# A change to a kernel

A Trainium2 kernel in raw Bass. Each change is traced through the code before it is run; then its result is given, and at the end why.

## The inputs

From the reference program:

~~~python
kernel_name = 'mk_gps_d2_gnn_r16_2d9c27'
~~~

The reference program's inputs, by name, type and shape:

~~~text
x: float32 [625, 1024]
src: int32 [20625]
dst: int32 [20625]
edge_type_8: int32 [20625]
L0_gnn_weight: float32 [8, 1024, 1024]
L0_gnn_root: float32 [1024, 1024]
L0_gnn_bias: float32 [1024]
L0_gnn_w_gate: float32 [2048, 1024]
L0_gnn_b_gate: float32 [1024]
L0_mix_W_qkv: float32 [3072, 1024]
L0_mix_b_qkv: float32 [3072]
L0_mix_W_proj: float32 [1024, 1024]
L0_mix_b_proj: float32 [1024]
L0_mix_proj_mat: float32 [64, 64]
L0_ffn_ln_g: float32 [1024]
L0_ffn_ln_b: float32 [1024]
L0_ffn_w1: float32 [256, 1024]
L0_ffn_w2: float32 [1024, 256]
L1_gnn_W: float32 [1024, 1024]
L1_gnn_b: float32 [1024]
L1_mix_Wq: float32 [1024, 1024]
L1_mix_bq: float32 [1024]
L1_mix_Wk: float32 [1024, 1024]
L1_mix_bk: float32 [1024]
L1_mix_Wv: float32 [1024, 1024]
L1_mix_bv: float32 [1024]
L1_mix_Wo: float32 [1024, 1024]
L1_mix_bo: float32 [1024]
L1_mix_P: float32 [64, 64]
L1_ffn_Wg_s: float32 [128, 1024]
L1_ffn_Wu_s: float32 [128, 1024]
L1_ffn_Wd_s: float32 [1024, 128]
L1_ffn_Wg: float32 [8, 128, 1024]
L1_ffn_Wu: float32 [8, 128, 1024]
L1_ffn_Wd: float32 [8, 1024, 128]
L1_ffn_Wr: float32 [8, 1024]
L1_ffn_rb: float32 [8]
~~~

## The kernel

This version passes the check below. Parts that the changes do not touch are left out, as marked.

~~~python
import itertools
import numpy as np
import concourse.bass as bass
from concourse import mybir
from concourse.alu_op_type import AluOpType as ALU
F32 = mybir.dt.float32
F32R = mybir.dt.float32r
F16 = mybir.dt.float16
BF16 = mybir.dt.bfloat16
I32 = mybir.dt.int32
I16 = mybir.dt.int16
U16 = mybir.dt.uint16
ACT = mybir.ActivationFunctionType
AX = mybir.AxisListType
NODES, D = 625, 1024
P, T = 125, 5
KT = D // 128
# ... lines 18 to 38 left out
NST = 4
NSL = 8
B_PRE0, B_PROJ0, B_PRE1, B_PROJ1, NBIAS = 0, 10, 12, 20, 22
def build(nc, a, out):
    PE, DVE, ALE, POOL, SP = nc.tensor, nc.vector, nc.scalar, nc.gpsimd, nc.sync
    sems = {}
    def S(name):
        if name not in sems:
            sems[name] = nc.alloc_semaphore(name)
        return sems[name]
# ... lines 49 to 54 left out
    def at(name, shape, dt, offset):
        return nc.alloc_sbuf_tensor_at(name, shape, dt, offset=offset)
    R_STREAM = region(NST * 2048 + 2 * NSL * 2048)
    R_XT = region(2 * KT * NP2 * 4)
    R_A = region(50176)
    R_XN = region(2 * T * D * 2)
    R_NAT = region(T * D * 4)
    R_RING = region(T * 2048)
    R_EXTRA = region(20480)
    R_CONST = region(6144)
    R_SMALL = region(2560)
    R_KV = region(1184)
    w_stage = at("w_stage", [128, NST, 512], F32, R_STREAM)
    w_hi = at("w_hi", [128, NSL, 512], F32R, R_STREAM + NST * 2048)
    w_lo = at("w_lo", [128, NSL, 512], F32R, R_STREAM + NST * 2048 + NSL * 2048)
    xt_hi = at("xt_hi", [128, KT, NP2], F32R, R_XT)
    xt_lo = at("xt_lo", [128, KT, NP2], F32R, R_XT + KT * NP2 * 4)
    xn_hi = at("xn_hi", [P, T, D], F16, R_XN)
    xn_lo = at("xn_lo", [P, T, D], F16, R_XN + T * D * 2)
    nat = at("nat", [P, T, D], F32, R_NAT)
    ring = at("ring", [P, T, 512], F32, R_RING)
    ps = nc.alloc_psum_tensor("ps", [128, 8, 512], F32)
    cpl = [R_CONST]
    def const(name, shape, dt):
        o = cpl[0]
        n = int(np.prod(shape[1:])) * mybir.dt.size(dt)
        cpl[0] += n + (-n) % 32
        assert cpl[0] <= R_CONST + 6144
        return at(name, shape, dt, o)
    ident = const("ident", [128, 128], F32)
    ident16 = const("ident16", [128, 128], BF16)
    iota1_16 = const("iota1_16", [128, NP2], F16)
    ones16 = const("ones16", [128, 128], F16)
    ones = const("ones", [128, 128], F32)
    ones_b = const("ones_b", [128, 1], BF16)
    zero = const("zero", [128, 1], F32)
    R_EARLY = cpl[0]
    iota_i = const("iota_i", [128, NP2], I16)
    iota16 = const("iota16", [128, NP2], F16)
    ltri = const("ltri", [128, 128], F32)
    spl = [R_SMALL]
    def small(name, shape, dt):
        o = spl[0]
        n = int(np.prod(shape[1:])) * mybir.dt.size(dt)
        spl[0] += n + (-n) % 32
        assert spl[0] <= R_SMALL + 2560, name
        return at(name, shape, dt, o)
    stats = small("stats", [P, T, 2, 6], F32)
    mv = small("mv", [P, T, 2], F32)
    va = small("va", [P, T], F32)
# ... lines 105 to 111 stand in the diff
    rgam = small("rgam", [128, 2], F32)
    qcur = small("qcur", [128, 1], I32)
    qcand = small("qcand", [128, 1], I32)
    q_rank, q_cand, q_took, q_top, q_part = (
        small(n, [128, 1], F32) for n in ("q_rank", "q_cand", "q_took", "q_top", "q_part"))
    qs = small("qs", [128, 1], F32)
    p_iota = small("p_iota", [128, 1], F32)
    p_iota_i = small("p_iota_i", [128, 1], I32)
    qrs = small("qrs", [128, 1], F32)
    pre = nc.dram_tensor("pre", [G_PRE0, T, P, 512], F32, kind="Internal").ap()
    ao_dram = nc.dram_tensor("ao_dram", [P, T, D], F32, kind="Internal").ap()
    lanes = {"pe": PE, "dve": DVE, "act": ALE}
    phase_no = [0]
    def meet():
        phase_no[0] += 1
        for n, e in lanes.items():
            e.drain().then_inc(S("ph_" + n), 1)
        for n, e in lanes.items():
            for o in lanes:
                if o != n:
                    e.wait_ge(S("ph_" + o), phase_no[0])
    seq = {}
    def nxt(name, by=1):
        seq[name] = seq.get(name, 0) + by
        return seq[name]
    def sig(ins, name):
        ins.then_inc(S(name), 1)
        return (name, nxt(name))
    def dma(dst, src, name, eng=None):
        (eng or ALE).dma_start(dst, src).then_inc(S(name), 16)
        return (name, nxt(name, 16))
    def dma_after(mark, dst, src, name):
        ALE.wait_ge(S(mark[0]), mark[1])
        return dma(dst, src, name)
    def wait(eng, *marks):
        for name, v in marks:
            eng.wait_ge(S(name), v)
    stream = a["stream"]
    def load_chunk(c, q, shift=0):
        SP.wait_ge(S("split_done"), c + 1)
        SP.dma_start(w_stage[:, q % NST, :],
                     stream[bass.ds(c + shift, 1)].rearrange("a p f -> p (a f)")).then_inc(S(f"landed{q % NST}"), 16)
# ... lines 154 to 158 left out
    AHEAD = NST + NSL - 2
    C_REL, C_PROJ, C_GATE, C_L1 = 80, 208, 224, 240
    L1_ORDER = (2, 4, 6, 3, 5, 7, 0, 1)
    def load_x(eng, m):
        eng.dma_start(nat[:, m, :], a["x"][m * P:(m + 1) * P, :]).then_inc(S(f"ld_x{m}"), 16)
# ... lines 164 to 167 left out
    for c in range(NST):
        load_chunk(c, c)
    for c in range(NST, NSL):
        load_chunk(c, c)
    for nm, dst in (("src", ed_src), ("dst", ed_dst), ("typ", ed_typ)):
        SP.dma_start(dst[:], a[nm].rearrange("(p c) -> p c", c=EC)).then_inc(S("ld_edges"), 16)
    SP.wait_ge(S("bd_zero"), 1)
    for i in range(2):
        SP.dma_start(bd[64 * i:64 * i + 64, 64 * i:64 * i + 64], a["pm0"]).then_inc(S("ld_bd"), 16)
    load_rounds(NSL, C_REL)
    for c in range(C_REL, C_REL + AHEAD):
        load_chunk(c, c % NSL, KT * G_PROJ)
    POOL.iota(iota_i[:], pattern=[[1, NP2]], base=0, channel_multiplier=0)
    POOL.iota(p_iota_i[:], pattern=[[0, 1]], base=0, channel_multiplier=1)
    POOL.memset(ident[:], 0.0)
    POOL.memset(ones[:], 1.0)
    POOL.memset(zero[:], 0.0)
    POOL.drain()
    POOL.affine_select(out=ident[:], in_=ident[:], compare_op=ALU.not_equal, fill=1.0, base=0,
                       pattern=[[-1, 128]], channel_multiplier=1)
    POOL.affine_select(out=ltri[:], in_=ones[:], compare_op=ALU.is_gt, fill=0.0, base=0,
                       pattern=[[1, 128]], channel_multiplier=-1)
    POOL.drain().then_inc(S("consts"), 1)
    POOL.sem_inc(S("split_done"), NST)
    POOL.wait_ge(S("ld_x2"), 16)
    for m in (3, 4):
        load_x(POOL, m)
    def split_chunk(c, q, turn):
        POOL.wait_ge(S(f"landed{q % NST}"), 16 * turn)
        POOL.wait_ge(S("w_used"), c + 1)
        POOL.tensor_tensor(w_hi[:, q, :], w_stage[:, q % NST, :], zero[:].to_broadcast([128, 512]),
                           ALU.add).then_inc(S("hi_done"), 1)
        POOL.wait_ge(S("hi_done"), c + 1)
        POOL.tensor_tensor(w_lo[:, q, :], w_stage[:, q % NST, :], w_hi[:, q, :].bitcast(F32),
                           ALU.subtract).then_inc(S("split_done"), 1)
    def split_rounds(first, last):
        with POOL.Fori(first // NSL, last // NSL) as i:
            for q in range(NSL):
                split_chunk(i * NSL + q, q, 2 * i + q // NST + 1)
    C_HAND, C_BACK = 32, 86
    def split_low(c, q):
        POOL.wait_ge(S("hi_done"), c + 1)
        POOL.tensor_tensor(w_lo[:, q, :], w_stage[:, q % NST, :], w_hi[:, q, :].bitcast(F32),
                           ALU.subtract).then_inc(S("split_done"), 1)
    for c in range(NSL):
        split_low(c, c)
    POOL.wait_ge(S("split_done"), NST + C_BACK)
# ... lines 215 to 221 stand in the diff
        split_chunk(c, c % NSL, c // NST + 1)
    def split_act(c):
        ALE.wait_ge(S(f"landed{c % NST}"), 16 * (c // NST + 1))
        ALE.wait_ge(S("w_used"), c + 1)
        ALE.activation(w_hi[:, c % NSL, :], w_stage[:, c % NST, :], ACT.Copy).then_inc(S("hi_done"), 1)
    def split_dve(c):
        DVE.wait_ge(S("hi_done"), c + 1)
        DVE.tensor_tensor(w_lo[:, c % NSL, :], w_stage[:, c % NST, :], w_hi[:, c % NSL, :].bitcast(F32),
                          ALU.subtract).then_inc(S("split_done"), 1)
    PE.sem_inc(S("w_used"), NSL)
    DVE.wait_ge(S("consts"), 1)
    DVE.tensor_copy(iota16[:], iota_i[:])
    DVE.tensor_scalar(iota1_16[:], iota_i[:], 1.0, None, ALU.add)
    DVE.tensor_copy(p_iota[:], p_iota_i[:])
    DVE.tensor_copy(ident16[:], ident[:])
    DVE.memset(ones16[:], 1.0)
    DVE.memset(ones_b[:], 1.0)
    done = {"chunks": 0, "groups": 0}
    DVE.sem_inc(S("bank_free"), T)
    def stats_tile(src, m, halves_=(0, 1)):
        for h in halves_:
            DVE.bn_stats(stats[:, m, h, :], src[:, m, h * 512:(h + 1) * 512])
    def stats_finish():
        DVE.drain()
        for m in range(T):
            DVE.bn_aggr(mv[:, m, :], stats[:, m, :, :])
        DVE.drain()
        DVE.tensor_scalar(va[:], mv[:, :, 1], 1e-5, None, ALU.add)
        mk = sig(DVE.drain(), "dve_step")
        wait(ALE, mk)
        mk = sig(ALE.activation(t5[:], va[:], ACT.Sqrt), "act_step")
        wait(DVE, mk)
        newton_rsqrt()
    def ln_tile(src, dst, m):
        return DVE.tensor_scalar(dst[:, m, :], src[:, m, :], mv[:, m, 0:1], rs[:, m:m + 1], ALU.subtract, ALU.mult)
    def ln_split(src, dst):
        stats_finish()
        low = {}
        def lower(m):
            b = 2 * (m % 4)
            wait(DVE, high[m])
            for j in range(2):
                t_ = DVE.tensor_tensor(xt_lo[:, 4 * j:4 * j + 4, m * P:(m + 1) * P], bank_view(b + j),
                                       xt_hi[:, 4 * j:4 * j + 4, m * P:(m + 1) * P].bitcast(F32), ALU.subtract)
# ... lines 266 to 287 left out
    def newton_rsqrt():
        DVE.reciprocal(rs[:], t5[:])
        DVE.drain()
        DVE.tensor_tensor(t5[:], rs[:], rs[:], ALU.mult)
# ... lines 292 to 296 left out
        DVE.tensor_tensor(rs[:], rs[:], t5[:], ALU.mult)
# ... lines 298 to 301 left out
    def transpose_split(src, width, nk, hi, lo):
        free = []
        for k in range(nk):
# ... lines 305 to 315 left out
            DVE.tensor_tensor(lo[0:width, k, 0:C1], ps[0:width, b, 0:C1],
                              hi[0:width, k, 0:C1].bitcast(F32), ALU.subtract)
            free.append(sig(DVE.tensor_tensor(lo[0:width, k, C1:NODES], ps[0:width, b + 1, 0:C2],
                                              hi[0:width, k, C1:NODES].bitcast(F32), ALU.subtract), "tr_lo"))
# ... lines 320 to 323 left out
    def dense_pe(g, c0, g0, extra_wait=None, between=None):
        for k in range(KT):
            if extra_wait:
                extra_wait(k)
            PE.wait_ge(S("split_done"), NST + c0 + g * KT + k + 1)
# ... lines 329 to 339 left out
    def dense_pe_rows(g, c0, g0):
        for m in range(T):
            PE.wait_ge(S("bank_free"), (g + g0) * T + m + 1)
            for k in range(KT):
                if m == 0:
                    PE.wait_ge(S("split_done"), NST + c0 + g * KT + k + 1)
# ... lines 346 to 356 left out
    def dense_to_pre(groups, bias0, side):
# ... lines 358 to 362 left out
        def load_bias(g):
            ALE.wait_ge(S("bank_free"), (g + g0) * T + T)
            ALE.dma_start(bias_t[:], a["bias"][bass.ds(g + bias0, 1), :].to_broadcast([P, 512])).then_inc(S("b" + tag), 16)
# ... lines 366 to 390 left out
    def first_stats(m):
        DVE.wait_ge(S(f"ld_x{m}"), 16)
        stats_tile(nat, m)
        DVE.drain()
        DVE.bn_aggr(mv[:, m, :], stats[:, m, :, :])
        DVE.drain()
        DVE.tensor_scalar(va[:, m:m + 1], mv[:, m, 1:2], 1e-5, None, ALU.add)
        DVE.drain().then_inc(S("x_var"), 1)
    def newton_row(m):
        r, t, v_ = rs[:, m:m + 1], t5[:, m:m + 1], va[:, m:m + 1]
# ... lines 401 to 406 left out
        DVE.tensor_scalar(t, t, -0.5, 1.5, ALU.mult, ALU.add)
        DVE.drain()
        DVE.tensor_tensor(r, r, t, ALU.mult)
        DVE.drain()
    def first_norm(m):
        DVE.wait_ge(S("x_dev"), m + 1)
        newton_row(m)
        ln_tile(nat, nat, m).then_inc(S("x_norm"), 1)
    def first_low(m):
        DVE.wait_ge(S("x_hi"), m + 1)
        for j in range(2):
            t_ = DVE.tensor_tensor(xt_lo[:, 4 * j:4 * j + 4, m * P:(m + 1) * P], first_view(m, j),
                                   xt_hi[:, 4 * j:4 * j + 4, m * P:(m + 1) * P].bitcast(F32), ALU.subtract)
        t_.then_inc(S("x_low"), 1)
    def first_dev(m):
        ALE.wait_ge(S("x_var"), m + 1)
        ALE.activation(t5[:, m:m + 1], va[:, m:m + 1], ACT.Sqrt).then_inc(S("x_dev"), 1)
    def first_high(m):
        ALE.wait_ge(S("x_turn"), m + 1)
        for j in range(2):
            t_ = ALE.activation(xt_hi[:, 4 * j:4 * j + 4, m * P:(m + 1) * P], first_view(m, j), ACT.Copy)
        t_.then_inc(S("x_hi"), 1)
    def first_turn(m):
        PE.wait_ge(S("x_norm"), m + 1)
        if m >= 2:
            PE.wait_ge(S("x_low"), m - 1)
        for k in range(KT):
            t_ = PE.transpose(ps[:, first_banks(m)[k // 4], (k % 4) * P:(k % 4 + 1) * P], nat[:, m, k * 128:(k + 1) * 128],
                              ident[0:P, 0:P])
        t_.then_inc(S("x_turn"), 1)
    first_stats(0)
    first_norm(0)
    first_stats(1)
    first_norm(1)
    first_low(0)
    first_stats(2)
    first_low(1)
    first_norm(2)
    first_stats(3)
    first_norm(3)
    first_low(2)
    first_stats(4)
# ... lines 449 to 454 stand in the diff
    split_act(0)
    first_high(1)
    split_act(1)
    first_dev(2)
    for c in (2, 3):
        split_act(c)
    first_dev(3)
    first_high(2)
    for c in (4, 5, 6):
        split_act(c)
    first_dev(4)
    first_high(3)
    split_act(7)
    first_high(4)
    first_turn(0)
    first_turn(1)
    PE.wait_ge(S("x_low"), 2)
    for rows in ((0, 1), (2, 3, 4)):
        if rows[0]:
            PE.wait_ge(S("x_low"), T)
        for k in range(KT):
            PE.wait_ge(S("split_done"), NST + k + 1)
            for m in rows:
                if k == 0:
                    PE.wait_ge(S("bank_free"), m + 1)
                last = three(ps[0:P, m, :], xt_hi[:, k, m * P:(m + 1) * P], xt_lo[:, k, m * P:(m + 1) * P],
                             w_hi[:, k, :], w_lo[:, k, :], k == 0, k == KT - 1)
                if m == T - 1:
                    last.then_inc(S("w_used"), 1)
                elif k == KT - 1:
                    last.then_inc(S("bank_full"), 1)
            if rows[0] == 0 and k in (1, 3, 6):
                first_turn(2 + k // 3)
    for m in range(T):
        mk_xn = sig(ALE.activation(xn_hi[:, m, :], nat[:, m, :], ACT.Copy), "act_step")
    def natural16():
        wait(DVE, mk_xn)
        for m in range(T):
            DVE.tensor_tensor(xn_lo[:, m, :], nat[:, m, :], xn_hi[:, m, :], ALU.subtract)
        DVE.drain()
    NB = 626
    adj = at("adj", [P, NBUCKET * NB], I16, R_A)
# ... lines 497 to 526 left out
    assert r_hot + sc_per * 1248 <= R_NAT + T * D * 4
# ... lines 528 to 534 left out
    def split_low_dve(first, last):
        if first == NSL:
            DVE.wait_ge(S("split_done"), NST + NSL)
        for c in range(first, last):
            split_dve(c)
    def bucket_counts(evacuate):
# ... lines 541 to 560 left out
        for b in (0, half):
            DVE.tensor_tensor(key_hot[:, b:b + half], e_key[:].unsqueeze(1).to_broadcast([P, half, EC]),
                              iota16[0:P, b:b + half].unsqueeze(2).to_broadcast([P, half, EC]), ALU.is_equal)
# ... lines 564 to 574 left out
        DVE.tensor_tensor(b_tot[:], scan[:, :, EC - 1], b_beg[:], ALU.subtract)
# ... lines 576 to 580 left out
    def group_buckets(mk):
# ... lines 582 to 592 left out
        DVE.tensor_tensor(b_cum[:], b_cum[:], b_grp[:], ALU.subtract)
# ... lines 594 to 599 left out
        DVE.tensor_tensor(b_off[:], b_off[:], b_beg[:], ALU.subtract)
# ... lines 601 to 605 left out
    def positions(evacuate):
        DVE.tensor_tensor(scan[:], scan[:], b_off[:].unsqueeze(2).to_broadcast([P, NBUCKET, EC]), ALU.add)
# ... lines 608 to 652 left out
    def scatter_act(c, j):
        ALE.wait_ge(S("sc_hot"), c + 1)
        if not row_on_dve(j):
            ALE.activation(sc_row[j][:], sc_lo[j][:], ACT.Copy, scale=e_row1[:, bass.ds(c, 1)])
        ALE.activation(sc_col[j][:], sc_lo[j][:], ACT.Copy, scale=e_col1[:, bass.ds(c, 1)]).then_inc(S("sc_scaled"), 1)
# ... lines 658 to 701 left out
    def beside(dense, evacuate, load_bias, store):
# ... lines 703 to 713 left out
        for g in range(3):
            load_bias(g)
            for c in range((g + 1) * KT, (g + 2) * KT):
                split_act(c)
            store(g)
        load_bias(3)
        for c in range(C_HAND, C_HAND + 4):
            split_act(c)
        wait(ALE, mk)
        mk_zero = sig(ALE.activation(adj[:].bitcast(F32), zero[0:P, :].to_broadcast([P, NBUCKET * NB // 2]), ACT.Copy), "act_step")
# ... lines 724 to 748 left out
        DVE.wait_ge(S("split_done"), NST + C_HAND)
        evacuate(SC0 - 1)
        for c in range(C_HAND + 4, C_HAND + LEAD):
            split_act(c)
            split_dve(c)
        store(SC0 - 1)
        for i in range(SC_GROUPS):
            load_bias(i + SC0)
            for k in range(KT):
                for j in range(sc_per):
                    scatter_act((i * KT + k) * sc_per + j, j)
                    if j == 2:
                        split_act(C_HAND + LEAD + i * KT + k)
# ... lines 762 to 796 left out
        def chunk_at(h, n):
            c = C_HAND + LEAD + (SC_GROUPS + h) * KT + first_of[h].get(n, C_BACK)
            return c if c < C_BACK else None
# ... lines 800 to 802 left out
        for h in range(HI_GROUPS):
            if h < HI_GROUPS - 1:
                load_bias(h + HI0)
            else:
                r = B_PRE0 + G_PRE0 - 1
                ALE.dma_start(last_pre[:], a["bias"][r:r + 1, :].rearrange("(o g) f -> o g f", o=1).to_broadcast(
                    [P, T, 512])).then_inc(S("st_last"), 16)
            for n in range(per):
                if chunk_at(h, n):
                    split_act(chunk_at(h, n))
# ... lines 813 to 847 left out
    ao = at("ao", [P, T, D], F32, R_A)
    z = at("z", [P, T, D], F32, R_A)
    x1 = at("x1", [P, T, D], F32, R_A + T * D * 4)
    w1 = at("w1", [128, KT, FFN0], F32, R_EXTRA)
    w2 = at("w2", [128, FFN0 // 128, D], F32, R_EXTRA + 8192)
    bias_p = at("bias_proj0", [P, 2, 512], F32, R_EXTRA + 16384)
    lng = at("lng", [P, D], F32, R_EXTRA)
    lnb = at("lnb", [P, D], F32, R_EXTRA + D * 4)
    w1q = at("w1q", [128, KT, FFN0], BF16, R_RING)
    w2q = at("w2q", [128, FFN0 // 128, D], BF16, R_RING + 4096)
    gsum = small("gsum", [128, 2], F32)
# ... lines 859 to 875 left out
    for g in range(2):
        SP.dma_start(nat[:, :, g * 512:(g + 1) * 512], pre[g].rearrange("t p f -> p t f")).then_inc(S(f"ld_u{g}"), 16)
    for c in range(C_REL + AHEAD, C_REL + 2 * NSL):
        load_chunk(c, c % NSL, KT * G_PROJ)
    load_rounds(C_REL + 2 * NSL, C_PROJ - NSL, KT * G_PROJ)
    def sp_late(c):
        if c == C_PROJ - 4:
# ... lines 883 to 885 left out
        if C_PROJ - 3 <= c < C_PROJ + 2:
            m = c - (C_PROJ - 3)
            SP.dma_start(x1[:, m, :], a["x"][m * P:(m + 1) * P, :]).then_inc(S("ld_res"), 16)
        if c == C_PROJ + 2:
            SP.wait_ge(S("mt_ready"), 1 + 16 * REL)
            SP.dma_start(w1[:], a["w1t"]).then_inc(S("ld_w"), 16)
        if c == C_PROJ + 3:
            SP.dma_start(w2[:], a["w2t"]).then_inc(S("ld_w"), 16)
        if c == C_PROJ + 4:
            SP.dma_start(bias_p[:], a["bias"][B_PROJ0:B_PROJ0 + 2, :].rearrange("(o g) f -> o g f", o=1).to_broadcast(
                [P, 2, 512])).then_inc(S("ld_bp"), 16)
        if c in (C_PROJ + 12, C_PROJ + 14):
            g = (c - C_PROJ - 12) // 2
            SP.wait_ge(S("feed_full"), KT)
            SP.dma_start(z[:, :, g * 512:(g + 1) * 512], pre[2 + g].rearrange("t p f -> p t f")).then_inc(S("ld_z"), 16)
        if c == C_GATE + 4:
            SP.wait_ge(S("wq_done"), 2)
            SP.dma_start(lng[:], a["ln_g"].to_broadcast([P, D])).then_inc(S("ld_ln"), 16)
            SP.dma_start(lnb[:], a["ln_b"].to_broadcast([P, D])).then_inc(S("ld_ln"), 16)
    for c in range(C_PROJ - NSL, C_L1 + NSL):
        sp_late(c)
        load_chunk(c, c % NSL, KT * G_PROJ if c < C_PROJ else C_REL - C_PROJ if c < C_GATE else
                   L1_ORDER[0] * KT if c >= C_L1 else 0)
# ... lines 909 to 913 left out
    def counts_split(r):
# ... lines 915 to 918 left out
        DVE.tensor_tensor(a_lo[:].rearrange("p t x -> p (t x)"), n, a_hi[:].rearrange("p t x -> p (t x)"),
                          ALU.subtract).then_inc(S("a_ready"), 1)
# ... lines 921 to 939 left out
    def feed_dve(k, n):
        DVE.wait_ge(S("feed_hi"), n + 1)
        DVE.tensor_tensor(xt_lo[:, k, 0:C1], ps[:, 5 + n % 2, 0:C1], xt_hi[:, k, 0:C1].bitcast(F32), ALU.subtract)
        DVE.tensor_tensor(xt_lo[:, k, C1:NODES], ps[:, 7, 128 * (n % 2):128 * (n % 2) + P],
                          xt_hi[:, k, C1:NODES].bitcast(F32), ALU.subtract).then_inc(S("feed_lo"), 1)
# ... lines 945 to 994 left out
    def relation_pe(r, more):
        PE.wait_ge(S("a0_Dd"), r + 1)
        for i in range(2, 18):
# ... lines 998 to 1003 left out
            for t in range(T):
                agg(xn_hi, a_hi, t, t == 0, False)
            with PE.If(many):
                for t in range(T):
                    agg(xn_hi, a_lo, t, False, False)
                    agg(xn_lo, a_lo, t, False, False)
            for t in range(T):
                t_ = agg(xn_lo, a_hi, t, False, t == T - 1)
            t_.then_inc(S("ag_full"), 1)
        def mean_ready(k):
            PE.wait_ge(S("mt_ready"), 1 + r * 16 + 2 * k + 2)
        def beside_first(k, m):
            if m == T - 1 and k in (1, 4, 6):
                {1: att_pe_a, 4: att_pe_b, 6: att_pe_c}[k](r)
        def beside_second(k, m):
            if m == T - 1 and k == 2:
                att_pe_d(r, more)
            if m == T - 1 and k == 3 and not more:
                PE.wait_ge(S("ld_ao"), 16)
                PE.wait_ge(S("a0_Dd"), REL + 1)
            if m == T - 1 and k >= 3 and not more:
                feed_pe(ao, k - 3, k - 3)
        dense_pe(r * 2, c0, g0, mean_ready, beside_first)
        if more:
            PE.wait_ge(S("a0_Ca"), r + 1)
            PE.wait_ge(S("a0_Cd"), r + 1)
            counts_pe(r + 1)
        dense_pe(r * 2 + 1, c0, g0, None, beside_second)
    PE.wait_ge(S("ld_bd"), 32)
    counts_pe(0)
    with PE.Fori(0, REL - 1) as r:
        relation_pe(r, True)
    with PE.Fori(REL - 1, REL) as r:
        relation_pe(r, False)
    def relation_act(r):
        for i in range(2, 18):
            h0, hn = halves[i % 2]
            j = i - 2
            ALE.wait_ge(S("ag_scaled"), r * 16 + j + 1)
            ALE.activation(xt_hi[:, j // 2, h0:h0 + hn], mtmp[j % 4][:, 0:hn], ACT.Copy).then_inc(S("mt_hi"), 1)
        ALE.wait_ge(S("a0_A"), r + 1)
        ALE.activation(qt[:, 1, 0:C1], ps[:, 6, 0:C1], ACT.Copy).then_inc(S("a0_Aa"), 1)
        ALE.wait_ge(S("a0_Bd"), r + 1)
        fview = qkf[:].rearrange("p i t f -> p (i t) f")
# ... lines 1048 to 1053 stand in the diff
        ALE.dma_start(ao_dram[:, :, bass.ds(r * 128, 128)], qkf[:, 0]).then_inc(S("a0_st"), 16)
        ALE.wait_ge(S("a0_st"), r * 16 + 16)
        ALE.wait_ge(S("st_last"), 16 + 16 * T)
        load_head(ALE, r + 1)
    relation_act(REL - 1)
    ALE.wait_ge(S("va_ready"), 1)
# ... lines 1060 to 1065 stand in the diff
            DVE.wait_ge(S("ag_full"), r * 18 + i + 2)
            DVE.tensor_scalar(rcnt[:, h0:h0 + hn], ps[:, bank, 0:hn], 1.0, None, ALU.max).then_inc(S("ag_free"), 1)
        DVE.wait_ge(S("ag_free"), 3 + r * 18 + 2)
        DVE.reciprocal(rcnt[:, 0:NODES], rcnt[:, 0:NODES]).then_inc(S("rcnt"), 1)
    def att_dve_front(r):
        DVE.wait_ge(S("a0_A"), r + 1)
        DVE.tensor_copy(qt[:, 0, 0:C1], ps[:, 5, 0:C1])
        DVE.tensor_copy(qt[:, :, C1:NODES],
                        ps[:, 7, 0:256].rearrange("p (i n) -> p i n", i=2)[:, :, 0:P]).then_inc(S("a0_Ad"), 1)
        DVE.wait_ge(S("a0_B"), r + 1)
        for i in range(2):
            DVE.tensor_reduce(mx[:, i, 0:8], ps[0:P, 5 + i, :].rearrange("p (t f) -> p t f", f=64), AX.X, ALU.max)
        DVE.tensor_reduce(mx[:, :, 8:10], ps[0:P, 7, 0:256].rearrange("p (i t f) -> p i t f", i=2, f=64), AX.X, ALU.max)
        DVE.drain()
        for i in range(2):
            DVE.tensor_tensor(qkf[:, i, 0:4, :].rearrange("p t (s f) -> p (t s) f", s=2),
                              ps[0:P, 5 + i, :].rearrange("p (t f) -> p t f", f=64),
                              mx[:, i, 0:8].unsqueeze(2).to_broadcast([P, 8, 64]), ALU.subtract)
        DVE.tensor_tensor(qkf[:, :, 4, :].rearrange("p i (s f) -> p i s f", s=2),
                          ps[0:P, 7, 0:256].rearrange("p (i s f) -> p i s f", i=2, f=64),
                          mx[:, :, 8:10].unsqueeze(3).to_broadcast([P, 2, 2, 64]), ALU.subtract).then_inc(S("a0_Bd"), 1)
        DVE.wait_ge(S("a0_C"), r + 1)
        DVE.tensor_copy(qft[:, C1:NODES], ps[:, 6, 0:P])
        for s in range(2):
            h = slice(64 * s, 64 * s + 64)
            DVE.tensor_copy(kv[h, 64 * s:64 * s + 64], ps[h, 6, 128 + 64 * s:192 + 64 * s])
            DVE.tensor_copy(kv[h, 128 + s:129 + s], ps[h, 6, 256:257])
        DVE.drain().then_inc(S("a0_Cd"), 1)
    def att_dve_back(r, heads):
        DVE.wait_ge(S("a0_D"), r + 1)
        parts = ((7, 0, 3), (5, 3, 2))
        for bk, m0, n in parts:
            v_ = ps[0:P, bk, 0:130 * n].rearrange("p (t f) -> p t f", f=130)
            DVE.tensor_scalar(den[:, m0:m0 + n, :], v_[:, :, 128:130], 1e-6, None, ALU.add)
        DVE.drain()
        DVE.reciprocal(den[:], den[:])
        DVE.drain()
        for bk, m0, n in parts:
            v_ = ps[0:P, bk, 0:130 * n].rearrange("p (t f) -> p t f", f=130)
            t_ = DVE.tensor_tensor(heads[:, m0:m0 + n, :].rearrange("p t (s f) -> p t s f", s=2),
                                   v_[:, :, 0:128].rearrange("p t (s f) -> p t s f", s=2),
                                   den[:, m0:m0 + n, :].unsqueeze(3).to_broadcast([P, n, 2, 64]), ALU.mult)
        t_.then_inc(S("a0_Dd"), 1)
    def relation_dve(r, more, early=None):
        DVE.wait_ge(S("rcnt"), r + 1)
        def low(j):
            h0, hn = halves[j % 2]
            DVE.wait_ge(S("mt_hi"), r * 16 + j + 1)
            DVE.tensor_tensor(xt_lo[:, j // 2, h0:h0 + hn], mtmp[j % 4][:, 0:hn],
                              xt_hi[:, j // 2, h0:h0 + hn].bitcast(F32), ALU.subtract).then_inc(S("mt_ready"), 1)
# ... lines 1116 to 1138 left out
        for gg in range(2):
            if gg:
                if more:
                    counts_dve(r + 1)
                    att_dve_back(r, qkf[:, 0])
                else:
                    att_dve_back(r, ao[:, :, 7 * 128:8 * 128])
                    for k in range(5):
                        feed_dve(k, k)
            DVE.wait_ge(S(f"ld_u{gg}"), 16)
            for m in range(T):
                wait_bank(DVE, r * 2 + gg, m, c0, g0)
                u_ = nat[:, m, gg * 512:(gg + 1) * 512]
                DVE.wait_ge(S("bank_free"), (r * 2 + g0) * T + T)
                DVE.tensor_tensor(u_, u_, ps[0:P, m, :], ALU.add).then_inc(S("bank_free"), 1)
    def degrees():
        DVE.tensor_reduce(va[:], relation_counts(REL - 1).rearrange("p (t x) -> p t x", x=NB), AX.X, ALU.add)
        DVE.drain()
        DVE.tensor_scalar(va[:], va[:], 1.0, None, ALU.add)
        DVE.drain().then_inc(S("va_ready"), 1)
    counts_dve(0)
    relation_dve(0, True, last_evacuate)
    with DVE.Fori(1, REL - 1) as r:
        relation_dve(r, True)
    relation_dve(REL - 1, False)
    done["chunks"] += REL * 2 * KT
    done["groups"] += REL * 2
    c0, g0 = done["chunks"], done["groups"]
    c1, g1 = c0 + 2 * KT, g0 + 2
    assert (c0, c1) == (C_PROJ, C_GATE)
    def proj_first(k, m):
        if m == T - 1 and k < 3:
            feed_pe(ao, 5 + k, 5 + k)
    def proj_second(k, m):
        if (k, m) == (0, T - 1):
            PE.wait_ge(S("rgam"), 1)
        if m == T - 1:
            feed_pe(nat, k, KT + k)
    dense_pe(0, c0, g0, lambda k: PE.wait_ge(S("feed_lo"), k + 1), proj_first)
    PE.wait_ge(S("gsum"), 1)
    PE.matmul(ps[:, 7, 504:506], ones[:], gsum[:], start=True, stop=True, skip_group_check=True).then_inc(S("gam"), 1)
    dense_pe(1, c0, g0, None, proj_second)
# ... lines 1181 to 1186 stand in the diff
        ALE.activation(wf, wf, ACT.Copy, scale=rgam[:, i:i + 1], bias=MAGIC).then_inc(S("w_round"), 1)
    for k in range(KT):
        kc = slice(k * 128, (k + 1) * 128)
        feed_act(k, KT + k)
        ALE.activation(nat[:, :, kc], nat[:, :, kc], ACT.Tanh).then_inc(S("tanh"), 1)
        if k < 2:
            w, wq = ((w1, w1q), (w2, w2q))[k]
# ... lines 1194 to 1199 stand in the diff
        feed_dve(k, k)
    DVE.wait_ge(S("ld_w"), 32)
# ... lines 1202 to 1220 stand in the diff
            o = x1[:, m, g * 512:(g + 1) * 512]
            DVE.tensor_tensor(o, o, ps[0:P, m, :], ALU.add).then_inc(S("bank_free"), 1)
# ... lines 1223 to 1231 stand in the diff
    DVE.drain()
    DVE.reciprocal(rgam[:], gam[:])
    DVE.drain().then_inc(S("rgam"), 1)
    for k in range(KT):
        feed_dve(k, KT + k)
        if k < 2:
            DVE.wait_ge(S("w_round"), k + 1)
            wf = (w1, w2)[k][:].rearrange("p k f -> p (k f)")
            DVE.tensor_scalar(wf, wf, MAGIC - 1.0, MAGIC + 1.0, ALU.max, ALU.min).then_inc(S("w_clip"), 1)
        if k >= 1:
            less_xn(k - 1)
# ... lines 1243 to 1251 stand in the diff
        DVE.drain()
        DVE.tensor_tensor(x1[:, :, c], x1[:, :, c], z[:, :, c], ALU.add)
        DVE.drain()
    def gate_evac(g, m):
        c = slice(g * 512, g * 512 + 512)
        wait_bank(DVE, g, m, c1, g1)
        DVE.tensor_tensor(z[:, m, c], nat[:, m, c], ps[0:P, m, :], ALU.mult).then_inc(S("bank_free"), 1)
        DVE.wait_ge(S("bank_free"), (g + g1 + 1) * T + m + 1)
        DVE.tensor_tensor(x1[:, m, c], x1[:, m, c], z[:, m, c], ALU.add)
        DVE.drain()
        stats_tile(x1, m, (g,))
    N_SEG, SEG = 8, 128
    habs = at("habs", [P, T, D], F32, R_XN)
    glabs = at("glabs", [P, T, FFN0], F32, R_XN + 10240)
    cand = {w: at(f"cand{w}", [P, T * w // SEG * 8], F32, R_EXTRA + 16384) for w in (D, FFN0)}
    def candidates(source, name, width, m):
        for j in range(2):
            DVE.wait_ge(S(name), 2 * m + j + 1)
            n = width // SEG // 2
            for i in range(j * n, (j + 1) * n):
                o = (m * 2 * n + i) * 8
                DVE.max(cand[width][:, o:o + 8], source[:, m, i * SEG:(i + 1) * SEG])
    def absolute(source, target, name, width, m):
        for j in range(2):
            c = slice(j * width // 2, (j + 1) * width // 2)
            ALE.activation(target[:, m, c], source[:, m, c], ACT.Abs).then_inc(S(name), 1)
    def norm_var(m):
        DVE.drain()
        DVE.bn_aggr(mv[:, m, :], stats[:, m, :, :])
        DVE.drain()
        DVE.tensor_scalar(va[:, m:m + 1], mv[:, m, 1:2], 1.0 + 1e-5, 1e-10, ALU.mult, ALU.add)
        DVE.drain().then_inc(S("h_var"), 1)
    def norm_rows(m):
        r, t, v_ = rs[:, m:m + 1], t5[:, m:m + 1], va[:, m:m + 1]
        DVE.wait_ge(S("h_dev"), m + 1)
        DVE.reciprocal(r, t)
        DVE.drain()
        DVE.tensor_tensor(t, r, r, ALU.mult)
        DVE.drain()
        DVE.tensor_tensor(t, t, v_, ALU.mult)
        DVE.drain()
# ... lines 1293 to 1295 left out
        DVE.scalar_tensor_tensor(nat[:, m, :], x1[:, m, :], mv[:, m, 0:1], lng[:], ALU.subtract, ALU.mult)
        DVE.drain()
        DVE.scalar_tensor_tensor(nat[:, m, :], nat[:, m, :], r, lnb[:], ALU.mult, ALU.add).then_inc(S("h_norm"), 1)
# ... lines 1299 to 1304 left out
    for m in range(T):
        gate_evac(1, m)
        norm_var(m)
        if m >= 1:
            candidates(habs, "h_abs", D, m - 1)
# ... lines 1310 to 1313 left out
        absolute(nat, habs, "h_abs", D, m)
    candidates(habs, "h_abs", D, T - 1)
    for c in range(C_L1, C_L1 + NSL):
        split_act(c)
    done["chunks"] += 4 * KT
    done["groups"] += 4
    q_top8 = small("q_top8", [P, 8], F32)
    q_hot8 = small("q_hot8", [P, 15, 8], F32)
    q_thr = small("q_thr", [P, 15], F32)
    q_cnt15 = small("q_cnt15", [P, 15], F32)
    q_ok15 = small("q_ok15", [128, 15], F32)
    q_steps = small("q_steps", [128, 3], F32)
    q_halves = small("q_halves", [128, 3], F32)
    q_full = small("q_full", [P, 1], F32)
    q_many = small("q_many", [128, 1], I32)
    q_over = small("q_over", [P, 1], F32)
    q_part7 = small("q_part7", [80, 7], F32)
    ROUNDS = 5
    RANKED = (D, FFN0)
    def find_rank(h, width, rank, beside=None):
# ... lines 1334 to 1393 left out
        DVE.tensor_tensor(q_rank[:], q_rank[:], ps[:, 1, 0:1], ALU.subtract)
        DVE.memset(q_cand[:], 0.0)
        for r in range(4):
# ... lines 1397 to 1400 left out
            DVE.tensor_tensor(q_hot8[:], q_top8[:].unsqueeze(1).to_broadcast([P, 15, 8]),
                              q_thr[:].unsqueeze(2).to_broadcast([P, 15, 8]), ALU.is_ge)
# ... lines 1403 to 1423 left out
    def search_all(h, width, rank):
# ... lines 1425 to 1427 left out
        key_hi = at(tag + "_hi", [P, n], I16, R_XN)
        key_lo = at(tag + "_lo", [P, n], U16, R_XN + 10240)
# ... lines 1430 to 1443 left out
        def count_dve(name, i, keys, beside=None):
            for j, n_ in enumerate(pieces):
                c = slice(starts[j] * 128, (starts[j] + n_) * 128)
                DVE.tensor_scalar(mask[:, c], keys[:, c], q_took[0:P, :], q_cand[0:P, :], ALU.subtract,
# ... lines 1448 to 1472 left out
        def search_dve():
# ... lines 1474 to 1482 left out
            DVE.tensor_tensor(q_rank[:], q_rank[:], ps[:, 1, 0:1], ALU.subtract)
# ... lines 1484 to 1506 left out
    def quant_product(h, hq, width, hqt, product):
        nk = width // 128
        back = {}
        def front(m):
# ... lines 1511 to 1514 left out
            wait(PE, sig(ALE.activation(hq[:, m, :], h[:, m, :], ACT.Copy, bias=-MAGIC), "act_step"))
# ... lines 1516 to 1531 left out
    hq = at("hq", [P, T, D], BF16, R_EXTRA)
    hqt = at("hqt", [128, KT, NODES], BF16, R_XN)
    gl = at("gl", [P, T, FFN0], F32, R_NAT)
    glq = at("glq", [P, T, FFN0], BF16, R_EXTRA)
    glt = at("glt", [128, FFN0 // 128, NODES], BF16, R_XN)
    early = iter(range(C_L1, C_L1 + NSL))
# ... lines 1538 to 1540 left out
    find_rank(nat, D, 3201, split_next)
# ... lines 1542 to 1547 left out
    quant_product(nat, hq, D, hqt, up0)
    for m in range(T):
        wait(ALE, up_marks[m])
        ALE.activation(gl[:, m, :], ps[0:P, m, 0:FFN0], ACT.Gelu, scale=qrs[0:P, :]).then_inc(S("gl_done"), 1)
# ... lines 1552 to 1557 left out
    def round_gl(m):
# ... lines 1559 to 1562 left out
        ALE.activation(glq[:, m, :], gl[:, m, :], ACT.Copy, bias=-MAGIC).then_inc(S("gl_done"), 1)
# ... lines 1564 to 1585 left out
    def down_add(m):
        for h in range(2):
            DVE.wait_ge(S("down_full"), 2 * m + h + 1)
            o = x1[:, m, h * 512:(h + 1) * 512]
            DVE.scalar_tensor_tensor(o, ps[0:P, down_bank(m) + h, :], qrs[0:P, :], o, ALU.mult,
                                     ALU.add).then_inc(S("down_free"), 1)
    def down_var(m):
        DVE.drain()
        stats_tile(x1, m)
        DVE.drain()
        DVE.bn_aggr(mv[:, m, :], stats[:, m, :, :])
        DVE.drain()
        DVE.tensor_scalar(va[:, m:m + 1], mv[:, m, 1:2], 1e-5, None, ALU.add)
# ... lines 1599 to 1605 left out
    def again_norm(m):
# ... lines 1607 to 1610 left out
        ln_tile(x1, nat, m).then_inc(S("x_norm"), 1)
# ... lines 1612 to 1616 left out
    def again_low(m):
        DVE.wait_ge(S("x_hi"), T + m + 1)
        for j in range(2):
            t_ = DVE.tensor_tensor(xt_lo[:, 4 * j:4 * j + 4, m * P:(m + 1) * P], again_view(m, j),
                                   xt_hi[:, 4 * j:4 * j + 4, m * P:(m + 1) * P].bitcast(F32), ALU.subtract)
        t_.then_inc(S("x_low"), 1)
    def again_turn(m):
        PE.wait_ge(S("x_norm"), T + m + 1)
        PE.wait_ge(S("x_low") if m >= 2 else S("gl_copied"), T + m - 1 if m >= 2 else T)
        for k in range(KT):
            t_ = PE.transpose(ps[:, again_banks(m)[k // 4], (k % 4) * P:(k % 4 + 1) * P], nat[:, m, k * 128:(k + 1) * 128],
# ... lines 1628 to 1641 left out
    ct_lo = [at(f"ct_lo{k}", [P, NP2], F32R, R_A + 2 * T * D * 4 + k * 2560 if k < 3 else R_EXTRA + 2048 + 12544 + (k - 3) * 2528)
             for k in range(T)]
    c_nat = at("c_nat", [P, T, NODES], F32, R_NAT)
    h_nat = [at(f"h_nat{h}", [P, T, 512], F32, R_XN + h * 10240) for h in range(2)]
    hp_lo = [at(f"hp_lo{h}", [P, T, 512], F32R, R_XN + h * 10240) for h in range(2)]
    hp_hi = [at(f"hp_hi{h}", [P, T, 512], F32R, R_NAT + h * 10240) for h in range(2)]
    ao1 = at("ao1", [P, T, D], F32, R_A)
    bias_l1 = at("bias_l1", [P, 512], F32, R_EXTRA)
    bias_o = at("bias_o", [P, 2, 512], F32, R_NAT + 12544)
    qk_even = at("a1_qk0", [P, 2, T, 128], F32, R_XN)
    qk_odd = at("a1_qk1", [P, 2, T, 128], F32, R_XN + 5120)
# ... lines 1653 to 1655 left out
    vx_even = at("a1_vx0", [P, T, 130], F32, R_XN + 15296)
    vx_late_even = at("a1_vx2", [P, T, 130], F32, R_NAT + 15360)
    qt_early = at("a1_qt0", [128, 2, NODES], F32, R_XN + 10240)
# ... lines 1659 to 1667 left out
    assert c0 == C_L1
# ... lines 1669 to 1694 left out
    for c in range(C_L1 + NSL, C_P1 + 2 * NSL):
# ... lines 1696 to 1699 left out
        load_chunk(c, c % NSL, (L1_ORDER[(c - C_L1) // KT] - (c - C_L1) // KT) * KT if c < C_P1 else 0)
# ... lines 1701 to 1705 left out
    def load_bias1(g):
        ALE.wait_ge(S("bank_free"), (g + g0) * T + T)
        r = B_PRE1 + L1_ORDER[g]
        ALE.dma_start(bias_l1[:], a["bias"][r:r + 1, :].to_broadcast([P, 512])).then_inc(S("ld_bl1"), 16)
# ... lines 1710 to 1735 left out
    ALE.dma_start(bias_o[:], a["bias"][B_PROJ1:B_PROJ1 + 2, :].rearrange("(o g) f -> o g f", o=1).to_broadcast(
# ... lines 1737 to 1814 left out
    for rows in ((0, 1), (2, 3), (4,)):
        PE.wait_ge(S("x_low"), T + rows[-1] + 1)
        PE.wait_ge(S("down_free"), 6 if rows[0] == 0 else 2 * T)
        for k in range(KT):
            PE.wait_ge(S("split_done"), NST + c0 + k + 1)
# ... lines 1820 to 1846 left out
    def att1_act(s):
        if s in A_STEP:
            h = A_STEP.index(s)
            ALE.wait_ge(S("a1_A"), h + 1)
            ALE.activation(qt_of(h)[:, 1, 0:C1], ps[:, 6, 0:C1], ACT.Copy, scale=a1_scale).then_inc(S("a1_Aa"), 1)
# ... lines 1852 to 1859 left out
    def hp_act(h):
        if h == 1:
            ALE.wait_ge(S("a1_C"), HEADS2 - 1)
        for m in range(T):
            ALE.wait_ge(S("bank_free"), (6 + h + g0 + 1) * T + m + 1)
            ALE.activation(hp_hi[h][:, m, :], h_nat[h][:, m, :], ACT.Copy, scale=dis[:, m:m + 1]).then_inc(S("hp_hi"), 1)
# ... lines 1866 to 1887 left out
    def hp_dve(h, m):
        DVE.wait_ge(S("hp_hi"), h * T + m + 1)
        t_ = DVE.scalar_tensor_tensor(hp_lo[h][:, m, :], h_nat[h][:, m, :], dis[:, m:m + 1], hp_hi[h][:, m, :].bitcast(F32),
                                      ALU.mult, ALU.subtract)
        if m == T - 1:
            t_.then_inc(S("hp_ready"), 1)
    def att1_dve(s):
# ... lines 1895 to 1919 left out
        if s in D_STEP:
# ... lines 1921 to 1929 left out
            for bk, m0, n in parts:
                v_ = ps[0:P, bk, 0:130 * n].rearrange("p (t f) -> p t f", f=130)
                t_ = DVE.tensor_tensor(ao1[:, m0:m0 + n, h * 128:(h + 1) * 128].rearrange("p t (s f) -> p t s f", s=2),
                                       v_[:, :, 0:128].rearrange("p t (s f) -> p t s f", s=2),
                                       den[:, m0:m0 + n, :].unsqueeze(3).to_broadcast([P, n, 2, 64]), ALU.mult)
            t_.then_inc(S("a1_Dd"), 1)
    def agg1_dve(n):
# ... lines 1937 to 1941 left out
        o = x1[:, m, h * 512:(h + 1) * 512]
# ... lines 1943 to 1949 left out
    def ct_dve():
        for k in range(T):
# ... lines 1952 to 1956 left out
            for src, c in parts:
                t_ = DVE.tensor_tensor(ct_lo[k][:, c], src, ct_hi[:, k, c].bitcast(F32), ALU.subtract)
            t_.then_inc(S("ct_done"), 1)
        DVE.wait_ge(S("ld_bo"), 16)
        for g in range(2):
            o = x1[:, :, g * 512:(g + 1) * 512]
            DVE.tensor_tensor(o, o, bias_o[:, g, :].unsqueeze(1).to_broadcast([P, T, 512]), ALU.add)
# ... lines 1964 to 1989 left out
    def proj1_evac():
        for g in range(2):
            for m in range(T):
                wait_bank(DVE, g, m, C_P1, G_P1)
                o = x1[:, m, g * 512:(g + 1) * 512]
                DVE.tensor_tensor(o, o, ps[0:P, m, :], ALU.add).then_inc(S("bank_free"), 1)
                DVE.drain()
                stats_tile(x1, m, (g,))
# ... lines 1998 to 2016 left out
    mk = dma(rb[:], a["rb"].to_broadcast([P, NEXP]), "ld_wr")
# ... lines 2018 to 2021 left out
    DVE.tensor_tensor(wr_lo[:], wr[:], wr_hi[:].bitcast(F32), ALU.subtract)
    for n in (xt_hi, xt_lo):
        DVE.tensor_copy(n[:, :, NODES:NP2], zero[:].unsqueeze(1).to_broadcast([128, KT, 1]))
    mk_wr = sig(DVE.drain(), "dve_step")
    meet()
    ln_split(x1, nat)
# ... lines 2028 to 2035 left out
    hid = at("hid", [P, T, (NEXP + 1) * HID], F32, R_XN)
# ... lines 2037 to 2047 left out
    DVE.tensor_tensor(pr[:], ps[0:P, 7, 0:T * NEXP].rearrange("p (t e) -> p t e", t=T),
                      rb[:].unsqueeze(1).to_broadcast([P, T, NEXP]), ALU.add)
# ... lines 2050 to 2053 left out
    pj = pr[:].unsqueeze(2).to_broadcast([P, T, NEXP, NEXP])
    pe_ = pr[:].unsqueeze(3).to_broadcast([P, T, NEXP, NEXP])
# ... lines 2056 to 2058 left out
    DVE.tensor_tensor(eq[:], eq[:], low[:].unsqueeze(1).to_broadcast([P, T, NEXP, NEXP]), ALU.mult)
# ... lines 2060 to 2069 left out
    for g in range(G_UP + 1):
        experts = 2 if g < G_UP else 1
        if g == G_UP:
            for c in range(4):
                PE.wait_ge(S("split_done"), NST + c0 + g * KT + c + 1)
# ... lines 2075 to 2118 left out
    for h in range(2):
        for e in range(NEXP + 1):
            c = c0 + h * (NEXP + 1) + e
            q = c % NSL
            PE.wait_ge(S("split_done"), NST + c + 1)
# ... lines 2124 to 2132 left out
        for m in range(T):
# ... lines 2134 to 2137 left out
            o = x1[:, m, h * 512:(h + 1) * 512]
# ... lines 2139 to 2142 left out
def kernel(**inputs):
# ... lines 2144 to 2150 left out
    ups = np.stack([v["L1_ffn_Wg"], v["L1_ffn_Wu"]], axis=1).reshape(NEXP * 2 * HID, D).T
# ... lines 2152 to 2155 left out
    stream = np.concatenate(
        [chunks(v["L0_gnn_root"]), chunks(gate[D:]), chunks(v["L0_mix_W_qkv"].T), chunks(v["L0_mix_W_proj"].T)]
        + [chunks(v["L0_gnn_weight"][r]) for r in range(REL)]
        + [chunks(gate[:D])]
        + [chunks(v[n].T) for n in ("L1_gnn_W", "L1_mix_Wq", "L1_mix_Wk", "L1_mix_Wv", "L1_mix_Wo")]
        + [chunks(ups), shared, downs])
    bias = np.concatenate([v[n] for n in ("L0_gnn_bias", "L0_gnn_b_gate", "L0_mix_b_qkv", "L0_mix_b_proj", "L1_gnn_b",
                                          "L1_mix_bq", "L1_mix_bk", "L1_mix_bv", "L1_mix_bo")]).reshape(NBIAS, 512)
    arrays = {
        "stream": stream, "bias": bias, "x": v["x"], "src": v["src"], "dst": v["dst"], "typ": v["edge_type_8"],
        "pm0": v["L0_mix_proj_mat"].T, "pm1": v["L1_mix_P"].T, "ln_g": v["L0_ffn_ln_g"][None], "ln_b": v["L0_ffn_ln_b"][None],
        "w1t": v["L0_ffn_w1"].T.reshape(KT, 128, FFN0).transpose(1, 0, 2),
        "w2t": v["L0_ffn_w2"].T.reshape(FFN0 // 128, 128, D).transpose(1, 0, 2),
# ... lines 2169 to 2175 left out
    out = nc.dram_tensor("out_x", [NODES, D], F32, kind="ExternalOutput").ap()
# ... lines 2177 to 2179 left out
~~~

## The check

Each version is built for the chip and then run in the instruction-level simulator with its race detector on. The run must end, and the outputs must be finite and agree with the reference within bounds. A version can fail by a data race, a semaphore race, a deadlock, NaN or inf, wrong values, a read of memory that it has not written, or a refusal by the build. The simulator fills memory that was never written with NaN and refuses most reads of bytes that still belong to an earlier tile.

## Change 1, to the kernel above

~~~diff
--- before.py
+++ after.py
@@ -105,7 +105,7 @@
     rs = small("rs", [P, T], F32)
     t5 = small("t5", [P, T], F32)
     dis = small("dis", [P, T], F32)
-    rs_first = small("rs_first", [P, T], F32)
+    r_first, r_first1, m_first = (small(n, [P, T], F32) for n in ("r_first", "r_first1", "m_first"))
     flag = small("flag", [128, 1], F32)
     flag_i = small("flag_i", [128, 1], I32)
     gam = small("gam", [128, 2], F32)
@@ -215,7 +215,9 @@
     POOL.wait_ge(S("rcnt"), 1)
     for c in range(C_BACK, C_BACK + (-C_BACK) % NSL):
         split_chunk(c, c % NSL, c // NST + 1)
-    split_rounds(C_BACK + (-C_BACK) % NSL, C_L1)
+    split_rounds(C_BACK + (-C_BACK) % NSL, C_PROJ + KT)
+    for c in range(C_PROJ + KT, C_L1):
+        split_low(c, c % NSL)
     POOL.wait_ge(S("split_done"), NST + C_L1 + NSL)
     split_rounds(C_L1 + NSL, nloop * NSL)
     for c in range(nloop * NSL, NSTREAM):
@@ -449,6 +451,9 @@
     first_norm(4)
     first_low(3)
     first_low(4)
+    DVE.tensor_copy(r_first[:], rs[:])
+    DVE.tensor_scalar(r_first1[:], rs[:], 1.0, None, ALU.add)
+    DVE.scalar_tensor_tensor(m_first[:], mv[:, :, 0], -1.0, rs[:], ALU.mult, ALU.mult)
     first_dev(0)
     first_dev(1)
     first_high(0)
@@ -1048,6 +1053,11 @@
         ALE.activation(fview, fview, ACT.Exp, scale=att_scale, bias=eps_t[:]).then_inc(S("a0_E"), 1)
         ALE.wait_ge(S("a0_C"), r + 1)
         ALE.activation(qft[:, 0:C1], ps[:, 5, 0:C1], ACT.Copy).then_inc(S("a0_Ca"), 1)
+    xn32 = at("xn32", [P, T, D], F32, R_XN)
+    def norm_again(m):
+        ALE.activation(xn32[:, m, :], x1[:, m, :], ACT.Identity, scale=r_first[:, m:m + 1], bias=m_first[:, m:m + 1])
+        ALE.activation(x1[:, m, :], x1[:, m, :], ACT.Identity, scale=r_first1[:, m:m + 1],
+                       bias=m_first[:, m:m + 1]).then_inc(S("x_again"), 1)
     with ALE.Fori(0, REL - 1) as r:
         relation_act(r)
         ALE.wait_ge(S("a0_Dd"), r + 2)
@@ -1060,6 +1070,12 @@
     mk_deg = sig(ALE.activation(t5[:], va[:], ACT.Sqrt), "act_step")
     for k in range(KT):
         feed_act(k, k)
+        if k == 4:
+            ALE.wait_ge(S("ld_res"), 16 * T)
+            norm_again(0)
+            norm_again(1)
+    for m in (2, 3, 4):
+        norm_again(m)
     def counts_dve(r):
         for i in range(2):
             bank, h0, hn = ag_bank(i)
@@ -1181,6 +1197,9 @@
     dense_pe(0, c1, g1, lambda k: PE.wait_ge(S("feed_lo"), KT + k + 1))
     dense_pe_rows(1, c1, g1)
     MAGIC = 1.5 * 2.0 ** 23
+    ALE.wait_ge(S("split_done"), NST + C_PROJ + KT)
+    for c in range(C_PROJ + KT, C_GATE):
+        split_act(c)
     ALE.wait_ge(S("rgam"), 1)
     for i, w in enumerate((w1, w2)):
         wf = w[:].rearrange("p k f -> p (k f)")
@@ -1194,6 +1213,9 @@
             ALE.wait_ge(S("w_clip"), k + 1)
             ALE.activation(wq[:].rearrange("p k f -> p (k f)"), w[:].rearrange("p k f -> p (k f)"), ACT.Copy,
                            bias=-MAGIC).then_inc(S("wq_done"), 1)
+        split_act(C_PROJ + 2 * KT + k)
+    for c in range(C_GATE + KT, C_L1):
+        split_act(c)
     newton_after(mk_deg)
     DVE.tensor_copy(dis[:], rs[:])
     for k in range(5, KT):
@@ -1202,19 +1224,12 @@
     for i, w in enumerate((w1, w2)):
         DVE.tensor_reduce(gsum[:, i:i + 1], w[:].rearrange("p k f -> p (k f)"), AX.X, ALU.add, apply_absolute_value=True)
     DVE.drain().then_inc(S("gsum"), 1)
-    DVE.wait_ge(S("ld_res"), 16 * T)
     DVE.wait_ge(S("ld_bp"), 16)
-    for g in range(2):
-        o = x1[:, :, g * 512:(g + 1) * 512]
-        DVE.tensor_tensor(o, o, bias_p[:, g, :].unsqueeze(1).to_broadcast([P, T, 512]), ALU.add)
+    for m in range(T):
+        DVE.wait_ge(S("x_again"), m + 1)
+        o = x1[:, m, :]
+        DVE.tensor_tensor(o, o, bias_p[:].rearrange("p g f -> p (g f)"), ALU.add)
     DVE.drain()
-    def add_xn(m):
-        DVE.tensor_tensor(x1[:, m, :], x1[:, m, :], xn_hi[:, m, :], ALU.add)
-        DVE.drain()
-        DVE.tensor_tensor(x1[:, m, :], x1[:, m, :], xn_lo[:, m, :], ALU.add)
-        DVE.drain()
-    add_xn(0)
-    add_xn(1)
     def proj_evac(g):
         for m in range(T):
             wait_bank(DVE, g, m, c0, g0)
@@ -1223,9 +1238,7 @@
     def less_xn(k):
         kc = slice(k * 128, (k + 1) * 128)
         DVE.wait_ge(S("tanh"), k + 1)
-        DVE.tensor_tensor(nat[:, :, kc], nat[:, :, kc], xn_hi[:, :, kc], ALU.subtract)
-        DVE.drain()
-        DVE.tensor_tensor(nat[:, :, kc], nat[:, :, kc], xn_lo[:, :, kc], ALU.subtract)
+        DVE.tensor_tensor(nat[:, :, kc], nat[:, :, kc], xn32[:, :, kc], ALU.subtract)
     proj_evac(0)
     DVE.wait_ge(S("gam"), 1)
     DVE.tensor_scalar(gam[:], ps[:, 7, 504:506], 1.0 / (FFN0 * D), 1e-5, ALU.mult, ALU.add)
@@ -1243,9 +1256,6 @@
     proj_evac(1)
     less_xn(KT - 1)
     DVE.drain()
-    add_xn(2)
-    add_xn(3)
-    add_xn(4)
     def gate_front(g):
         c = slice(g * 512, g * 512 + 512)
         DVE.tensor_tensor(z[:, :, c], z[:, :, c], nat[:, :, c], ALU.mult)
~~~

### Trace

1. The hunks, in order.
 - `rs_first` gives way to `r_first, r_first1, m_first`, each [P, T] F32 in R_SMALL.
 - POOL's `split_rounds` now ends at `C_PROJ + KT` = 216. For c = 216..239 POOL runs only `split_low`.
 - DVE gains three instructions after `first_low(4)`.
 - `xn32` is placed at R_XN, and `norm_again(m)` on ALE writes `xn32` and `x1` and increments `x_again`.
 - ALE's feed loop calls `norm_again(0)` and `(1)` at k == 4 after a wait on `ld_res`; rows 2..4 follow the loop.
 - ALE gains `split_act` for 216..223 (before `rgam`), 224..231 (inside the tanh loop) and 232..239 (after it).
 - DVE's bias add now runs per row after `x_again`, and `add_xn` is removed.
 - `less_xn` subtracts `xn32` once.

2. Small space: each new tile takes 20 bytes padded to 32, so growth is 64 bytes. The printed `small` calls come to about 1952 of 2560 after the change. Some lines are left out, but the growth is small and `small` asserts its bound.

3. Are the inputs of the new DVE instructions settled? `newton_row(4)` ends in `DVE.tensor_tensor(r, r, t, ALU.mult)` then `DVE.drain()`, and `bn_aggr` for each row is followed by a drain. The Trainium skill warns that same-engine read-after-write on VectorE is unsafe without a wait; here drains stand between. The three new instructions read only `rs` and `mv`, not each other's outputs. `mv[:, :, 0]` and `rs[:]` are both [125, 5]. All columns 0..4 are written before `first_low(4)`.

4. Who orders ALE's first read of `r_first`? ALE passes `ALE.wait_ge(S("va_ready"), 1)` before the feed loop. That increment sits on a `DVE.drain()` in `degrees()`, far after the copies. The later overwrite of `rs` by `newton_after(mk_deg)` leaves the copies untouched.

5. Does `xn32` overwrite bytes still read? It spans 5·1024·4 = 20480 bytes, exactly `xn_hi` plus `xn_lo` (10240 each). Row 0 of `xn32` covers `xn_hi` rows 0 and 1. In the relations the readers are PE's `agg(xn_hi, ...)` and `agg(xn_lo, ...)`, for i = 2..17 of each relation. `relation_act(REL - 1)` waits `ag_scaled` up to r·16 + 16, whose last increment follows the last `ag_full`, and `ag_full` is on PE's last aggregate. ALE reaches `norm_again` only after that. The DVE readers `add_xn` and the old `less_xn` are removed. `habs`, also at R_XN, is written by `absolute` in the later row loop, after DVE's `less_xn(KT - 1)` has fed the gate and the norm.

6. Is `x1` loaded when ALE reads it? Five DMAs increment `ld_res`, and the wait is for 80, the full sum, so all have landed. Could that wait hang? The fifth DMA is issued in `sp_late(209)`, after `load_chunk(208)`, which needs `split_done` ≥ 209, that is chunk 204 split. POOL splits it once `w_used` ≥ 205: chunk 196 used, inside the last relation's first group. Feeds 0..4 have already been served by ALE, so neither DVE's `feed_dve(0..4)` nor PE's work on the last relation is held by this wait. The `mt_ready` wait on SP comes at 210, after the five. Lines 883–885 are left out, but the `ld_ao` that PE needs has the same upstream.

7. Values. `xn32` = x·r − mean·r, the layer norm. `x1` = x·(r + 1) − mean·r = x + xn, what bias plus `add_xn` gave. The first activation reads `x1`, and the second, behind it on ALE's queue, reads the same row and overwrites it in place. ScalarE computes `func(scale * in + bias)` with [P,1] operands, as the Trainium skill says under its activation page. `less_xn` still yields tanh − xn.

8. DVE's consumption: `x_again` is awaited at 1..5, the last increment being row 4. `bias_p` rearranged is [P, 1024], matching `x1[:, m, :]`. A `DVE.drain()` stands before `proj_evac(0)`. The removed `ld_res` wait is covered, since ALE waited for it before `x_again`. `less_xn` writes column slice kc of `nat` once, and a drain precedes `gate_front`.

9. Handover of splits at 216. POOL's full splits run over 88..215, rounds 11 to 26, so `hi_done` stands at 216 and `split_done` at 220. ALE waits `split_done` ≥ NST + 216 = 220 before its first `hi_done`, so increments from the two engines do not overlap. For c = 216, ALE waits landed0 ≥ 16·55 and `w_used` ≥ 217, then writes slot 0. POOL waits `hi_done` ≥ 217 and writes `w_lo` slot 0. The slot's reuse is guarded through ALE's `w_used`. The stage reload of chunk 220 waits `split_done` ≥ 221, which follows both reads.

10. Can ALE hang in 216..223? Chunk 223 needs `w_used` ≥ 224: chunk 215 used, the end of PE's projection group 0. That needs POOL's splits to 215, DVE's feeds 5..7 and relation evacuation, and ALE's feeds 5..7, which are earlier on ALE. SP's wait `feed_full` ≥ 8 at 220 is met by `proj_first` at k = 2. None needs `rgam`. DVE's `proj_evac(0)` needs `x_again` = 5, also earlier on ALE.

11. Tanh loop, k = 0: `feed_act(0, 8)` needs PE's feed 8, placed after chunk 216's last matmul, so `w_used` = 225 is already on its way and `split_act(224)` passes. Chunk 224's load needs chunk 220 split, done. At k = 1, chunk 225 likewise. SP stops at 228 for `wq_done` ≥ 2, given by ALE at k = 0 and 1 before it wants 228 at k = 4. At k = 4, loading 228 needs chunk 224 split, given at k = 0. At k = 7, chunk 231 needs chunk 223 used and 227 split; both precede.

12. Does DVE block ALE there? `w_clip` k + 1 precedes `less_xn(k)`, and `less_xn(k - 1)` needs tanh k, from ALE's previous trip. For 232..239, the last needs chunk 231 used: gate group 0, fed by `feed_lo` 16 and DVE evacuation of the projection. `h_dev` comes after on ALE, while DVE wants it only after group 1 rows, which need 239 split. No cycle appears.

13. The join at 240: `split_act(240..247)` is on the same ALE queue, so `hi_done` continues in order. DVE's `split_dve(240)` falls in the rank search, after the gate evacuation, hence after PE used 239 and after POOL's last low split.

14. Forecast: the riskiest access is `xn32` over `xn_hi`/`xn_lo`, closed by `ALE.wait_ge(S("ag_scaled"), r * 16 + j + 1)`. The second is the split handover, closed by `ALE.wait_ge(S("split_done"), NST + C_PROJ + KT)`. No fault was met; a pass is expected, with the left-out feed and load lines as the remaining risk.

Verdict before the run: it passes the check (chance of passing: 85 in 100).

### Result

The version passed the check. It also gave the right result on a Trainium2 chip.

## Why change 1 passed

A near version failed with a semaphore race:

~~~text
SemaphoreRace: Activation (I-12101) increments semaphore 114:hi_done from 216 to 217 and is not ordered after Pool (I-315)'s wait for it >= 214, which can be met by Pool (I-313) (incremented it to 214) and also by this update: on hardware the wait may pass after either.
~~~

From that version to this one:

~~~diff
--- before.py
+++ after.py
@@ -1198,4 +1198,5 @@
     dense_pe_rows(1, c1, g1)
     MAGIC = 1.5 * 2.0 ** 23
+    ALE.wait_ge(S("split_done"), NST + C_PROJ + KT)
     for c in range(C_PROJ + KT, C_GATE):
         split_act(c)
~~~

The place most likely to break is the handover of `hi_done` from POOL to ALE at chunk 216. POOL's `split_chunk(c)` raises `hi_done` and then waits for `c + 1`. The wait is meant to be met by POOL's own `w_hi` write, so an ALE increment must not be able to stand in for it.

Without the added line, ALE's `split_act(216)` itself waits only on `landed0` and `w_used`. Loading 216 needs `split_done` ≥ 217, which is NST + 213, so only chunks up to 212 are proved split. `w_used` ≥ 217 proves only that chunk 208 is used. POOL's wait for 214, in chunk 213, is therefore unordered with ALE's increment. The near version's message names this pair: ALE raising `hi_done` from 216 to 217 against POOL's wait for ≥ 214.

`ALE.wait_ge(S("split_done"), NST + C_PROJ + KT)` waits for 220. That needs 216 low splits, chunks 0 to 215. Each POOL low split follows its `hi_done` wait in the same queue, so every full-split wait is past before ALE increments. The rule behind the message: where an earlier increment already meets another engine's wait, a later increment that could also meet it must be ordered after that wait, or after the increments that the wait counted. The passing version also gave the right result on the chip; no chip run of the near version is shown.

The trace in hindsight. The forecast was right. Step 9 decided it: POOL's full splits end at 215, leaving `hi_done` at 216 and `split_done` at 220, and ALE waits for 220 before its increment for chunk 216. Two steps slip in wording. Step 7 says x + xn is what bias plus `add_xn` gave, though the bias is not in it and DVE still adds it afterwards. Step 9 starts POOL's full splits at 88, though 86 and 87 are split in full before the loop, and speaks of ALE's first `hi_done`, though ALE had raised it for earlier chunks such as 0 to 7. Steps 5, 6, 11 and 12 lean in part on left-out lines: where `ag_scaled` is raised, where `ld_ao` is issued, where `w_used` is raised inside `dense_pe`, and where ALE gives `h_dev`. The result settles the doubts about a hang in the tanh loop, and about reuse of `xn_hi` and `xn_lo` by `xn32`, for the runs made.

To carry over. When a change moves the increments of one counting semaphore from one engine to another partway, check that the new engine's first increment is ordered after the old engine's last waits on it, or after the increments that those waits counted; waits that only protect the buffers, such as `landed` and `w_used` here, may stop several counts short.
